# A change to a kernel

A Trainium2 kernel in raw Bass. Each change is traced through the code before it is run; then its result is given, and at the end why.

## The inputs

From the reference program:

~~~python
kernel_name = 'mk_dlrm_tower_d1_rec_r8_a5f555'
~~~

The reference program's inputs, by name, type and shape:

~~~text
dense_ctx: float32 [2048, 16]
ids: int32 [2048, 32]
tbl_0: float32 [1000, 64]
tbl_1: float32 [125000, 64]
tbl_2: float32 [1250, 64]
tbl_3: float32 [12500, 64]
tbl_4: float32 [12500, 64]
tbl_5: float32 [1250, 64]
tbl_6: float32 [1000, 64]
tbl_7: float32 [1000, 64]
tbl_8: float32 [12500, 64]
tbl_9: float32 [12500, 64]
tbl_10: float32 [125000, 64]
tbl_11: float32 [12500, 64]
tbl_12: float32 [125000, 64]
tbl_13: float32 [12500, 64]
tbl_14: float32 [1250, 64]
tbl_15: float32 [1000, 64]
tbl_16: float32 [1250, 64]
tbl_17: float32 [1250, 64]
tbl_18: float32 [12500, 64]
tbl_19: float32 [1000, 64]
tbl_20: float32 [12500, 64]
tbl_21: float32 [1000, 64]
tbl_22: float32 [1000, 64]
tbl_23: float32 [1000, 64]
tbl_24: float32 [1000, 64]
tbl_25: float32 [1000, 64]
tbl_26: float32 [1250, 64]
tbl_27: float32 [1250, 64]
tbl_28: float32 [1000, 64]
tbl_29: float32 [1000, 64]
tbl_30: float32 [1000, 64]
tbl_31: float32 [1000, 64]
W_top1: float32 [544, 512]
b_top1: float32 [512]
W_top2: float32 [512, 256]
b_top2: float32 [256]
W_top3: float32 [256, 1]
L0_rec_kernels: float32 [496, 64, 64]
~~~

## The kernel

This version passes the check below. Lines that stand in the diff are not repeated here, as marked.

~~~python
import concourse.bass as bass
from concourse import mybir
from contextlib import ExitStack
P = 128
BATCH, FIELDS, DIM = 2048, 32, 64
DENSE = 16
N1, N2 = 512, 256
COUPLES = FIELDS // 2
TILE = 512
TILES = BATCH // TILE
ROWSETS = TILE // P
GATHER_SLOTS = 4
# ... lines 13 to 18 stand in the diff
def interaction_units():
    units = []
    for i in range(FIELDS - 2, -1, -1):
        couples = list(range((i + 1) // 2 if i % 2 else i // 2, COUPLES))
        if i % 2 == 0:
            couples.reverse()
        units += [(i, m) for m in couples]
    for j in range(0, len(units), 2):
        if units[j][1] > units[j + 1][1]:
            units[j], units[j + 1] = units[j + 1], units[j]
    return units
def single(unit):
    return unit[0] == 2 * unit[1]
UNITS = interaction_units()
PAIRS = FIELDS * (FIELDS - 1) // 2
# ... lines 34 to 60 stand in the diff
    return c, 32 * q + 2 * s
def field_row(f):
# ... lines 63 to 72 stand in the diff
    ALU = mybir.AluOpType
# ... lines 74 to 84 stand in the diff
        twice = sb("twice", [P, 2, ROWSETS, 2, DIM], f32)
        sums_sb = sb("sums_sb", [P, TILE], f32)
        ids_now = sb("ids_now", [P, ROWSETS * FIELDS], i32)
        ones_strip = sb("ones_strip", [P, 62], f32)
        ident = sb("ident", [P, P], f32)
        b1_sb = sb("b1_sb", [P, J1], f32)
        b2_sb = sb("b2_sb", [P, J2], f32)
# ... lines 92 to 107 stand in the diff
        consts_made = sem("consts_made")
# ... lines 109 to 155 stand in the diff
            pool.wait_ge(ident_zeroed, 1)
            pool.affine_select(out=ident[:], in_=ident[:], compare_op=ALU.not_equal, fill=1.0, base=0,
                               pattern=[[-1, P]], channel_multiplier=1).then_inc(consts_made, 1)
            with pool.Fori(0, TILES) as t:
                pool.dma_start(ids_now[:], ids[:, bass.ds(t, 1), :].rearrange("p o n -> p (o n)")
                               ).then_inc(ids_loaded, 16)
# ... lines 162 to 178 stand in the diff
        @block.sync
        def _(sp):
# ... lines 181 to 389 stand in the diff
    from concourse.bass_utils import run_bass_kernel_spmd
    f32 = mybir.dt.float32
    nc = bacc.Bacc("TRN2", target_bir_lowering=False, num_devices=1)
    arrays = {}
    def dram_in(name, a):
        a = np.ascontiguousarray(a)
        arrays[name] = a
        return nc.dram_tensor(name, a.shape, mybir.dt.from_np(a.dtype), kind="ExternalInput").ap()
    ids = np.asarray(inputs["ids"]).reshape(TILES, ROWSETS, P, FIELDS).transpose(2, 0, 1, 3)
    ids = ids.reshape(P, TILES, ROWSETS * FIELDS)
    index = {}
    for i in range(FIELDS):
        for j in range(i + 1, FIELDS):
            index[(i, j)] = len(index)
    pair_k = np.asarray(inputs["L0_rec_kernels"])
    k = np.zeros((DIM, BLOCKS, DIM), pair_k.dtype)
    w_top1 = np.asarray(inputs["W_top1"])
    w1 = np.zeros((CHUNKS + 1, P, N1), w_top1.dtype)
    for u, (i, m) in enumerate(UNITS):
        c, row = z_row(u)
        for h in ((1,) if single((i, m)) else (0, 1)):
            k[:, 2 * u + h] = pair_k[index[(i, 2 * m + h)]]
            w1[c, row + h] = w_top1[FIELDS + index[(i, 2 * m + h)]]
    for f in range(FIELDS):
        w1[CHUNKS, field_row(f)] = w_top1[f]
    w1[CHUNKS, DENSE_ROW:DENSE_ROW + DENSE] = w_top1[FIELDS + PAIRS:]
    args = [
        dram_in("dense_t", np.asarray(inputs["dense_ctx"]).T),
        dram_in("ids", ids),
        [dram_in(f"tbl_{f}", np.asarray(inputs[f"tbl_{f}"])) for f in range(FIELDS)],
        dram_in("pair_k", k.reshape(DIM, BLOCKS * DIM)),
        dram_in("w1", w1.transpose(1, 0, 2)),
        dram_in("b1", np.asarray(inputs["b_top1"]).reshape(J1, P).T),
        dram_in("w2", np.asarray(inputs["W_top2"]).reshape(J1, P, N2).transpose(1, 0, 2)),
        dram_in("b2", np.asarray(inputs["b_top2"]).reshape(J2, P).T),
        dram_in("w3", np.asarray(inputs["W_top3"]).reshape(J2, P).T),
        nc.dram_tensor("sums", (CHUNKS + 1, P, BATCH), f32).ap(),
        nc.dram_tensor("out", (1, BATCH), f32, kind="ExternalOutput").ap(),
    ]
    tower_program(nc, *args)
    r = run_bass_kernel_spmd(nc, [arrays], core_ids=[0])
    return r.results[0]["out"].reshape(BATCH, 1)
~~~

## The check

Each version is built for the chip and then run in the instruction-level simulator with its race detector on. The run must end, and the outputs must be finite and agree with the reference within bounds. A version can fail by a data race, a semaphore race, a deadlock, NaN or inf, wrong values, a read of memory that it has not written, or a refusal by the build. The simulator fills memory that was never written with NaN and refuses most reads of bytes that still belong to an earlier tile. The race detector takes semaphore waits and drains, with what follows from them, as order. Queue order serves between TensorE's matmuls and transposes, except in the row-tile case below; on another engine it does not order a compute instruction's write after an earlier compute instruction's read, whatever the distance. It also counts as data races, when nothing orders them, two engines on one PSUM bank and 32-partition quadrant, reads included; two matmuls from different row tiles of one tiling mode into one bank and quadrant; and two Pool instructions in which different Q7 cores both read or both write the same 16 partitions, the cores being counted from each operand's start partition. A wait on an engine's compute instruction covers its earlier compute instructions. Most reads of SBUF or PSUM bytes last written under another tensor's name are refused, padding included.

## Change 1, to the kernel above

~~~diff
--- before.py
+++ after.py
@@ -13,6 +13,7 @@
 Y_SLOTS = 3
 PROD_SLOTS = 4
 QUADS = 4
+STACK_SLOTS = 4
 UNITS_PER_CHUNK = 64
 RAW_CHUNKS = 16
 RAW_SLOTS = 4
@@ -34,27 +35,52 @@
 BLOCKS = 2 * len(UNITS)
 CHUNKS = len(UNITS) // UNITS_PER_CHUNK
 RAW_BLOCKS = BLOCKS // RAW_CHUNKS
-def slot_ops():
-    ops = [("x", COUPLES - 1), ("x", COUPLES - 2)]
-    due = {}
+def plan():
+    ends = {UNITS[u][0]: u // 2 for u in range(len(UNITS))}
+    for u, (i, _) in enumerate(UNITS):
+        ends[i] = max(ends[i], u // 2)
+    begins_last = min(u for u, (i, _) in enumerate(UNITS) if i == 0) // 2
+    order = [("field", FIELDS - 1 - STACK_SLOTS)]
+    group = 0
     for j in range(len(UNITS) // 2):
-        for u in (2 * j, 2 * j + 1):
-            i = UNITS[u][0]
-            if i % 2 == 0 and i >= 4:
-                due[(i - 4) // 2] = j
-    for j in range(len(UNITS) // 2):
-        ops.append(("u", j))
-        ops += [("x", m) for m in sorted(due, reverse=True) if due[m] == j]
-    return ops
-OPS = slot_ops()
-N_OPS = len(OPS)
+        if j == begins_last:
+            order.append(("fields",))
+        order.append(("product", j))
+        order += [("field", i - STACK_SLOTS) for i in range(FIELDS - 2, STACK_SLOTS - 1, -1) if ends[i] == j]
+        if j % 2 == 1 and j >= 3:
+            order.append(("sum", group))
+            group += 1
+        for n in range(3):
+            if j == begins_last + 1 + 2 * n:
+                order.append(("next", FIELDS - 1 - n))
+    order.append(("sum", group))
+    order.append(("next", FIELDS - STACK_SLOTS))
+    return order, begins_last
+ORDER, FIELDS_AT = plan()
 N_PROD = len(UNITS) // 2
 N_GROUPS = N_PROD // 2
 GROUPS_PER_CHUNK = UNITS_PER_CHUNK // QUADS
-assert N_OPS % Y_SLOTS == 0 and N_PROD % PROD_SLOTS == 0
-assert len(UNITS) - COUPLES + len(UNITS) == PAIRS
-def op_at(kind, what):
-    return OPS.index((kind, what))
+N_Y = N_PROD + 1
+assert N_Y % Y_SLOTS == 0 and N_PROD % PROD_SLOTS == 0 and ORDER.count(("sum", N_GROUPS - 1)) == 1
+def y_at(j):
+    return j + (j >= FIELDS_AT)
+def last_use(m):
+    return max(u // 2 for u, (_, c) in enumerate(UNITS) if c == m)
+def split_places():
+    at, done = [], -1
+    for what in ORDER:
+        if what[0] == "product":
+            done = what[1]
+        elif what[0] in ("field", "next"):
+            at.append([what, done])
+    places = {}
+    for n, (what, done) in enumerate(at):
+        latest = at[n + 1][1] if n + 1 < len(at) else N_PROD - 1
+        if what[0] == "field":
+            latest = min(latest, min(u for u, (i, _) in enumerate(UNITS) if i == what[1]) // 2 - 1)
+        places.setdefault(min(done + 1, max(latest, done)), []).append(what)
+    return places
+SPLITS = split_places()
 def z_row(u):
     c, r = divmod(u, UNITS_PER_CHUNK)
     s, q = divmod(r, QUADS)
@@ -63,10 +89,14 @@
     s, q = divmod(f // 2, QUADS)
     return 32 * q + 2 * s + f % 2
 DENSE_ROW = 2 * (COUPLES // QUADS)
-EVACS = [("chunk", 0, 0), ("chunk", 1, 1), ("chunk", 2, 0), ("fields", CHUNKS, 0), ("chunk", 3, 1)]
+EVACS = [*range(CHUNKS - 1), CHUNKS, CHUNKS - 1]
 N_EVACS = len(EVACS)
 J1, J2 = N1 // P, N2 // P
-MLP = J1 + J2 + 1
+MLP_STEPS = [(layer, b, j) for layer, n in ((1, J1), (2, J2), (3, 1)) for b in range(2) for j in range(n)]
+MLP = len(MLP_STEPS)
+MLP_PASSES = TILES // 2
+def mlp_at(layer, b, j):
+    return MLP_STEPS.index((layer, b, j))
 def tower_program(nc, dense_t, ids, tables, pair_k, w1, b1, w2, b2, w3, sums, out):
     f32, f32r, i32 = mybir.dt.float32, mybir.dt.float32r, mybir.dt.int32
     ACT = mybir.ActivationFunctionType
@@ -74,11 +104,13 @@
     with ExitStack() as ctx:
         def sb(name, shape, dt):
             return ctx.enter_context(nc.sbuf_tensor(name, shape, dt))
+        def bank(name, shape):
+            return ctx.enter_context(nc.psum_tensor(name, shape, f32))
         def sem(name):
             return ctx.enter_context(nc.semaphore(name))
         k_split = sb("k_split", [P, BLOCKS, DIM], f32r)
-        x_hi = sb("x_hi", [P, 4, TILE], f32r)
-        x_lo = sb("x_lo", [P, 4, TILE], f32r)
+        x_hi = sb("x_hi", [P, STACK_SLOTS, TILE], f32r)
+        x_lo = sb("x_lo", [P, STACK_SLOTS, TILE], f32r)
         xt = sb("xt", [P, COUPLES, TILE], f32)
         prod = sb("prod", [P, PROD_SLOTS, 2 * TILE], f32)
         rows = sb("rows", [P, GATHER_SLOTS, ROWSETS, 2, DIM], f32)
@@ -92,16 +124,22 @@
         w3_sb = sb("w3_sb", [P, J2], f32)
         xt_flat = xt[:, :, :].rearrange("p m b -> p (m b)")
         raw_cols = RAW_BLOCKS * DIM
-        raw = [xt_flat[0:DIM, r * raw_cols:(r + 1) * raw_cols] for r in range(RAW_SLOTS)]
-        h_in = xt[:, 0:5, :]
-        w1_sb = xt[:, 5:10, :]
-        h1 = xt[:, 10:14, :]
-        h2 = xt[:, 14:16, :]
-        w2_sb = prod[:, 0, :].rearrange("p (k n) -> p k n", k=J1)
-        y_sb = prod[0:1, 1, 0:TILE]
-        y_banks = [ctx.enter_context(nc.psum_tensor(f"y{i}", [P, 2, TILE], f32)) for i in range(Y_SLOTS)]
-        acc = [ctx.enter_context(nc.psum_tensor(f"acc{i}", [P, TILE], f32)) for i in range(2)]
-        mlp_bank = [y_banks[b // 2][:, b % 2, :] for b in range(6)] + [acc[0][0:1, :]]
+        raw = [xt_flat[0:DIM, r * raw_cols:(r + 1) * raw_cols].rearrange("p (k e) -> p k e", e=DIM)
+               for r in range(RAW_SLOTS)]
+        prod_flat = prod[:, :, :].rearrange("p s b -> p (s b)").rearrange("p (s b) -> p s b", b=TILE)
+        rows_flat = rows[:, :, :, :, :].rearrange("p s c h d -> p (s c h d)").rearrange(
+            "p (s b) -> p s b", b=TILE)
+        w1_sb = xt[:, COUPLES - CHUNKS - 1:COUPLES, :]
+        w2_sb = twice[:, :, :, :, :].rearrange("p h c a d -> p (h c a d)").rearrange("p (k n) -> p k n", k=J1)
+        h_in_first = COUPLES - 2 * (CHUNKS + 1)
+        h_in = [xt[:, h_in_first:h_in_first + CHUNKS + 1, :], prod_flat[:, 0:CHUNKS + 1, :]]
+        h1 = [xt[:, J2:J2 + J1, :], rows_flat]
+        h2 = [xt[:, 0:J2, :], prod_flat[:, CHUNKS + 1:CHUNKS + 1 + J2, :]]
+        y_sb = [prod_flat[0:1, CHUNKS + 1 + J2, :], sums_sb[0:1, :]]
+        y_banks = [bank(f"y{i}", [P, 2, TILE]) for i in range(Y_SLOTS)]
+        acc = bank("acc", [P, TILE])
+        x_bank = bank("x_bank", [P, TILE])
+        mlp_bank = [y_banks[b // 2][:, b % 2, :] for b in range(2 * Y_SLOTS)] + [acc[:], x_bank[:]]
         ids_loaded = sem("ids_loaded")
         ident_zeroed = sem("ident_zeroed")
         strip_zeroed = sem("strip_zeroed")
@@ -109,47 +147,29 @@
         raw_loaded = [sem(f"raw_loaded{r}") for r in range(RAW_SLOTS)]
         k_high = sem("k_high")
         k_ready = sem("k_ready")
-        doubled = sem("doubled")
         pool_passed = sem("pool_passed")
         gathered = [sem(f"gathered{s}") for s in range(GATHER_SLOTS)]
+        doubled = sem("doubled")
+        transposed = sem("transposed")
+        x_copied = sem("x_copied")
+        x_split = sem("x_split")
         y_full = sem("y_full")
         y_free = sem("y_free")
-        x_copied = sem("x_copied")
-        stack_ready = sem("stack_ready")
         summed = sem("summed")
-        fields_summed = sem("fields_summed")
         acc_read = sem("acc_read")
         stored = sem("stored")
+        small_loaded = sem("small_loaded")
         weights_loaded = sem("weights_loaded")
-        small_loaded = sem("small_loaded")
-        h_loaded = sem("h_loaded")
+        h_loaded = [sem(f"h_loaded{b}") for b in range(2)]
         mlp_done = sem("mlp_done")
         mlp_read = sem("mlp_read")
-        out_stored = sem("out_stored")
+        out_stored = [sem(f"out_stored{b}") for b in range(2)]
         block = ctx.enter_context(nc.Block())
         def before(t, n):
             return (t + 1) * n
         ROWS_IN = COUPLES // GATHER_SLOTS * ROWSETS * 2 * 16
-        def double(act, t, k):
-            s = k % GATHER_SLOTS
-            act.wait_ge(gathered[s], ROWS_IN * t + (k // GATHER_SLOTS + 1) * (ROWSETS * 32))
-            for h in (1, 0):
-                nc.scalar.copy(twice[:, h, :, :, :],
-                               rows[:, s, :, h:h + 1, :].to_broadcast([P, ROWSETS, 2, DIM])).then_inc(doubled, 1)
-        def evac_after(e):
-            kind, c, _ = EVACS[e]
-            if kind == "fields":
-                return FIELDS_AT + 3
-            return (c + 1) * UNITS_PER_CHUNK // 2 + 2
-        def drain(act, t, e):
-            kind, c, bank = EVACS[e]
-            if kind == "fields":
-                act.wait_ge(fields_summed, t + 1)
-            else:
-                act.wait_ge(summed, before(t, N_GROUPS) + (c + 1) * GROUPS_PER_CHUNK)
-            act.wait_ge(stored, 16 * (t * N_EVACS + e + 1))
-            nc.scalar.copy(sums_sb[:], acc[bank][:]).then_inc(acc_read, 1)
-        FIELDS_AT = next(j for j in range(N_PROD) if UNITS[2 * j][0] == 0 or UNITS[2 * j + 1][0] == 0)
+        def nth(f):
+            return FIELDS - 1 - f
         @block.gpsimd
         def _(pool):
             pool.memset(ident[:], 0.0).then_inc(ident_zeroed, 1)
@@ -162,17 +182,17 @@
                 pool.wait_ge(ids_loaded, 16 * (t + 1))
                 pool.sem_inc(pool_passed, 1)
                 for k in range(COUPLES):
-                    m = COUPLES - 1 - k
+                    m, s = COUPLES - 1 - k, k % GATHER_SLOTS
                     pool.wait_ge(doubled, before(t, FIELDS) + 2 * (k - GATHER_SLOTS) + 2)
                     pool.sem_inc(pool_passed, 1)
                     for h in (1, 0):
                         for c in range(ROWSETS):
                             f = 2 * m + h
                             pool.indirect_dma_start(
-                                out=rows[:, k % GATHER_SLOTS, c, h, :], out_offset=None, in_=tables[f],
+                                out=rows[:, s, c, h, :], out_offset=None, in_=tables[f],
                                 in_offset=bass.IndirectOffsetOnAxis(
                                     ap=ids_now[:, c * FIELDS + f:c * FIELDS + f + 1], axis=0)
-                            ).then_inc(gathered[k % GATHER_SLOTS], 16)
+                            ).then_inc(gathered[s], 16)
                 for s in range(GATHER_SLOTS):
                     pool.wait_ge(gathered[s], before(t, ROWS_IN))
                     pool.sem_inc(pool_passed, 1)
@@ -181,209 +201,248 @@
             for r in range(RAW_CHUNKS):
                 if r >= RAW_SLOTS:
                     sp.wait_ge(k_ready, r - RAW_SLOTS + 1)
-                sp.dma_start(raw[r % RAW_SLOTS], pair_k[:, r * raw_cols:(r + 1) * raw_cols]
+                sp.dma_start(raw[r % RAW_SLOTS],
+                             pair_k[:, r * raw_cols:(r + 1) * raw_cols].rearrange("p (k e) -> p k e", e=DIM)
                              ).then_inc(raw_loaded[r % RAW_SLOTS], 16)
             sp.dma_start(b1_sb[:], b1).then_inc(small_loaded, 16)
             sp.dma_start(b2_sb[:], b2).then_inc(small_loaded, 16)
             sp.dma_start(w3_sb[:], w3).then_inc(small_loaded, 16)
-            with sp.Fori(0, TILES) as t:
-                for n, (_, c, _) in enumerate(EVACS):
-                    sp.wait_ge(acc_read, before(t, N_EVACS) + n + 1)
-                    sp.dma_start(sums[c, :, bass.ds(t * TILE, TILE)], sums_sb[:]
-                                 ).then_inc(stored, 16)
-            sp.wait_ge(y_free, (TILES + 1) * N_OPS)
-            sp.wait_ge(summed, (TILES + 1) * N_GROUPS)
-            sp.wait_ge(fields_summed, TILES)
+            def store_sums(t, n):
+                sp.wait_ge(acc_read, before(t, N_EVACS) + n + 1)
+                sp.dma_start(sums[EVACS[n], :, bass.ds(t * TILE, TILE)], sums_sb[:]).then_inc(stored, 16)
+            with sp.Fori(0, TILES - 1) as t:
+                for n in range(N_EVACS):
+                    store_sums(t, n)
+            t = TILES - 1
+            for n in range(N_EVACS - 1):
+                store_sums(t, n)
+            sp.wait_ge(transposed, TILES * FIELDS)
+            sp.dma_start(w2_sb, w2).then_inc(weights_loaded, 16)
+            sp.wait_ge(y_free, before(t, N_Y) + y_at(last_use(COUPLES - CHUNKS - 1)) + 1)
             sp.dma_start(w1_sb, w1).then_inc(weights_loaded, 16)
-            sp.dma_start(w2_sb, w2).then_inc(weights_loaded, 16)
-            sp.wait_ge(stored, 16 * (TILES * N_EVACS + 1))
-            with sp.Fori(0, TILES) as n:
-                sp.wait_ge(mlp_done, n * MLP + J1)
+            def load_h(n, b):
                 cols = bass.ds(n * TILE, TILE)
                 lo, hi = DENSE_ROW, DENSE_ROW + DENSE
-                sp.dma_start(h_in[:, 0:CHUNKS, :], sums[0:CHUNKS, :, cols].rearrange("c p b -> p c b")
-                             ).then_inc(h_loaded, 16)
-                sp.dma_start(h_in[0:lo, CHUNKS, :], sums[CHUNKS, 0:lo, cols]).then_inc(h_loaded, 16)
-                sp.dma_start(h_in[lo:hi, CHUNKS, :], dense_t[:, cols]).then_inc(h_loaded, 16)
-                sp.dma_start(h_in[hi:P, CHUNKS, :], sums[CHUNKS, hi:P, cols]).then_inc(h_loaded, 16)
-                sp.wait_ge(mlp_read, before(n, MLP) + MLP)
-                sp.dma_start(out[0:1, cols], y_sb).then_inc(out_stored, 16)
-            sp.wait_ge(out_stored, 16 * (TILES + 1))
+                sp.dma_start(h_in[b][:, 0:CHUNKS, :], sums[0:CHUNKS, :, cols].rearrange("c p b -> p c b")
+                             ).then_inc(h_loaded[b], 16)
+                sp.dma_start(h_in[b][0:lo, CHUNKS, :], sums[CHUNKS, 0:lo, cols]).then_inc(h_loaded[b], 16)
+                sp.dma_start(h_in[b][lo:hi, CHUNKS, :], dense_t[:, cols]).then_inc(h_loaded[b], 16)
+                sp.dma_start(h_in[b][hi:P, CHUNKS, :], sums[CHUNKS, hi:P, cols]).then_inc(h_loaded[b], 16)
+            sp.wait_ge(y_free, before(t, N_Y) + y_at(last_use(h_in_first)) + 1)
+            sp.wait_ge(stored, 16 * (N_EVACS + 1))
+            load_h(0, 0)
+            store_sums(t, N_EVACS - 1)
+            sp.wait_ge(summed, before(t, N_GROUPS) + N_GROUPS)
+            sp.wait_ge(stored, 16 * (TILES * N_EVACS + 1))
+            load_h(1, 1)
+            with sp.Fori(1, MLP_PASSES) as i:
+                for b in range(2):
+                    sp.wait_ge(mlp_done, i * MLP + mlp_at(1, b, J1 - 1) + 1)
+                    load_h(2 * i + b, b)
         @block.scalar
         def _(act):
             act.sem_inc(acc_read, N_EVACS)
             act.sem_inc(stored, 16)
             act.sem_inc(doubled, FIELDS)
             act.sem_inc(mlp_read, MLP)
-            act.sem_inc(out_stored, 16)
+            for b in range(2):
+                act.sem_inc(out_stored[b], 16)
+            def double(t, f):
+                k, s = nth(f) // 2, nth(f) // 2 % GATHER_SLOTS
+                act.wait_ge(gathered[s], ROWS_IN * t + (k // GATHER_SLOTS + 1) * (ROWSETS * 32))
+                nc.scalar.copy(twice[:, f % 2, :, :, :],
+                               rows[:, s, :, f % 2:f % 2 + 1, :].to_broadcast([P, ROWSETS, 2, DIM])
+                               ).then_inc(doubled, 1)
+            def copy_field(t, f):
+                act.wait_ge(transposed, FIELDS * t + nth(f) + 1)
+                if f < FIELDS - 1:
+                    nc.scalar.copy(x_hi[:, f % STACK_SLOTS, :], x_bank[:]).then_inc(x_copied, 1)
+                act.wait_ge(y_free, before(t, N_Y) - N_Y + y_at(last_use(f // 2)) + 1)
+                part = slice(DIM * (f % 2), DIM * (f % 2) + DIM)
+                nc.scalar.copy(xt[part, f // 2, :], x_bank[part, :]
+                               ).then_inc(x_copied, 1 if f < FIELDS - 1 else 2)
+            def read_sums(t, n, bank):
+                act.wait_ge(stored, 16 * (t * N_EVACS + n + 1))
+                nc.scalar.copy(sums_sb[:], bank).then_inc(acc_read, 1)
             for r in range(RAW_CHUNKS):
                 act.wait_ge(raw_loaded[r % RAW_SLOTS], 16 * (r // RAW_SLOTS + 1))
-                nc.scalar.copy(k_split[0:DIM, r * RAW_BLOCKS:(r + 1) * RAW_BLOCKS, :],
-                               raw[r % RAW_SLOTS].rearrange("p (k e) -> p k e", e=DIM)).then_inc(k_high, 1)
+                nc.scalar.copy(k_split[0:DIM, r * RAW_BLOCKS:(r + 1) * RAW_BLOCKS, :], raw[r % RAW_SLOTS]
+                               ).then_inc(k_high, 1)
+            double(0, FIELDS - 1)
+            double(0, FIELDS - 2)
             act.wait_ge(k_ready, RAW_CHUNKS)
+            for f in range(FIELDS - 1, FIELDS - 1 - STACK_SLOTS, -1):
+                copy_field(0, f)
+                double(0, f - 2)
             with act.Fori(0, TILES) as t:
-                evac = 0
-                double(act, t, 0)
-                for n, (kind, what) in enumerate(OPS):
-                    if kind == "x":
-                        m, k = what, COUPLES - 1 - what
-                        if k == 0:
-                            act.wait_ge(y_free, before(t, N_OPS))
-                        act.wait_ge(y_full, before(t, N_OPS) + n + 1)
-                        y = y_banks[n % Y_SLOTS]
-                        for h in (1, 0):
-                            part = slice(DIM * h, DIM * h + DIM)
-                            nc.scalar.copy(x_hi[:, 2 * (m % 2) + h, :], y[:, h, :]).then_inc(x_copied, 1)
-                            nc.scalar.copy(xt[part, m, :], y[part, h, :]).then_inc(x_copied, 1)
-                        if k + 1 < COUPLES:
-                            double(act, t, k + 1)
-                    elif evac < N_EVACS and evac_after(evac) == what:
-                        name, c, bank = EVACS[evac]
-                        drain(act, t, evac)
-                        evac += 1
-                while evac < N_EVACS:
-                    drain(act, t, evac)
-                    evac += 1
+                for what in ORDER:
+                    if what[0] == "field":
+                        f = what[1]
+                        copy_field(t, f)
+                        if f >= 2:
+                            double(t, f - 2)
+                        else:
+                            with act.If(t < TILES - 1):
+                                double(t + 1, f - 2 + FIELDS)
+                    elif what[0] == "next":
+                        with act.If(t < TILES - 1):
+                            copy_field(t + 1, what[1])
+                            double(t + 1, what[1] - 2)
+                    elif what[0] == "fields":
+                        act.wait_ge(y_full, before(t, N_Y) + FIELDS_AT + 1)
+                        read_sums(t, N_EVACS - 2, y_banks[FIELDS_AT % Y_SLOTS][:, 0, :])
+                    elif what[0] == "sum" and what[1] % GROUPS_PER_CHUNK == GROUPS_PER_CHUNK - 1:
+                        act.wait_ge(summed, before(t, N_GROUPS) + what[1] + 1)
+                        read_sums(t, EVACS.index(what[1] // GROUPS_PER_CHUNK), acc[:])
+            act.wait_ge(y_free, before(TILES - 1, N_Y) + N_Y)
+            act.wait_ge(summed, before(TILES - 1, N_GROUPS) + N_GROUPS)
+            act.wait_ge(stored, 16 * (TILES * N_EVACS + 1))
             act.wait_ge(small_loaded, 48)
-            with act.Fori(0, TILES) as n:
-                for j in range(J1 + J2):
-                    act.wait_ge(mlp_done, before(n, MLP) + j + 1)
-                    dst, bias = (h1[:, j, :], b1_sb[:, j:j + 1]) if j < J1 else \
-                        (h2[:, j - J1, :], b2_sb[:, j - J1:j - J1 + 1])
-                    nc.scalar.activation(dst, mlp_bank[j], ACT.Relu, bias=bias).then_inc(mlp_read, 1)
-                act.wait_ge(mlp_done, before(n, MLP) + MLP)
-                act.wait_ge(out_stored, 16 * (n + 1))
-                nc.scalar.copy(y_sb, mlp_bank[MLP - 1]).then_inc(mlp_read, 1)
+            with act.Fori(0, MLP_PASSES) as i:
+                for n, (layer, b, j) in enumerate(MLP_STEPS):
+                    act.wait_ge(mlp_done, before(i, MLP) + n + 1)
+                    src = mlp_bank[n % 8]
+                    if layer == 1:
+                        nc.scalar.activation(h1[b][:, j, :], src, ACT.Relu, bias=b1_sb[:, j:j + 1]
+                                             ).then_inc(mlp_read, 1)
+                    elif layer == 2:
+                        nc.scalar.activation(h2[b][:, j, :], src, ACT.Relu, bias=b2_sb[:, j:j + 1]
+                                             ).then_inc(mlp_read, 1)
+                    else:
+                        act.wait_ge(out_stored[b], 16 * (i + 1))
+                        nc.scalar.copy(y_sb[b], src[0:1, :]).then_inc(mlp_read, 1)
+                        act.wait_ge(mlp_read, before(i, MLP) + n + 1)
+                        act.dma_start(out[0:1, bass.ds((2 * i + b) * TILE, TILE)], y_sb[b]
+                                      ).then_inc(out_stored[b], 16)
+            for b in range(2):
+                act.wait_ge(out_stored[b], 16 * (MLP_PASSES + 1))
         @block.vector
         def _(dve):
             dve.memset(ones_strip[:], 0.0).then_inc(strip_zeroed, 1)
             dve.wait_ge(strip_zeroed, 1)
             dve.memset(ones_strip[0:DIM, 30:31], 1.0).then_inc(consts_made, 1)
             dve.memset(ones_strip[DIM:P, 31:32], 1.0).then_inc(consts_made, 1)
-            dve.sem_inc(y_free, N_OPS)
+            dve.sem_inc(y_free, N_Y)
             for r in range(RAW_CHUNKS):
-                cols = slice(r * RAW_BLOCKS, (r + 1) * RAW_BLOCKS)
+                blocks = slice(r * RAW_BLOCKS, (r + 1) * RAW_BLOCKS)
                 dve.wait_ge(k_high, r + 1)
-                nc.vector.tensor_tensor(k_split[DIM:P, cols, :],
-                                        raw[r % RAW_SLOTS].rearrange("p (k e) -> p k e", e=DIM),
-                                        k_split[0:DIM, cols, :], ALU.subtract).then_inc(k_ready, 1)
+                nc.vector.tensor_tensor(k_split[DIM:P, blocks, :], raw[r % RAW_SLOTS],
+                                        k_split[0:DIM, blocks, :], ALU.subtract).then_inc(k_ready, 1)
+            def split_field(t, f):
+                dve.wait_ge(x_copied, 2 * (FIELDS * t + nth(f)) + 2)
+                if f < FIELDS - 1:
+                    nc.vector.tensor_tensor(x_lo[:, f % STACK_SLOTS, :], x_bank[:],
+                                            x_hi[:, f % STACK_SLOTS, :], ALU.subtract).then_inc(x_split, 1)
+                else:
+                    dve.sem_inc(x_split, 1)
+            for f in range(FIELDS - 1, FIELDS - 1 - STACK_SLOTS, -1):
+                split_field(0, f)
             with dve.Fori(0, TILES) as t:
-                for n, (kind, what) in enumerate(OPS):
-                    y = y_banks[n % Y_SLOTS]
-                    if kind == "x":
-                        m, k = what, COUPLES - 1 - what
-                        for a, h in enumerate((1, 0)):
-                            dve.wait_ge(x_copied, 4 * (COUPLES * t + k) + 2 * a + 2)
-                            slot = 2 * (m % 2) + h
-                            ins = nc.vector.tensor_tensor(x_lo[:, slot, :], y[:, h, :],
-                                                          x_hi[:, slot, :], ALU.subtract)
-                            ins.then_inc(stack_ready, 1)
-                        dve.wait_ge(stack_ready, 2 * (COUPLES * t + k) + 2)
+                for j in range(N_PROD):
+                    if j == FIELDS_AT:
+                        dve.wait_ge(acc_read, before(t, N_EVACS) + N_EVACS - 1)
                         dve.sem_inc(y_free, 1)
-                    else:
-                        j = what
-                        dve.wait_ge(y_full, before(t, N_OPS) + n + 1)
-                        dve.wait_ge(summed, before(t, N_GROUPS) + (j - PROD_SLOTS) // 2 + 1)
-                        m0, m1 = UNITS[2 * j][1], UNITS[2 * j + 1][1]
-                        x = xt[:, m0:m0 + 2, :] if m1 > m0 else \
-                            xt[:, m0:m0 + 1, :].to_broadcast([P, 2, TILE])
-                        nc.vector.tensor_tensor(prod[:, j % PROD_SLOTS, :].rearrange("p (a b) -> p a b", a=2),
-                                                y[:, :, :], x, ALU.mult).then_inc(y_free, 1)
+                    dve.wait_ge(y_full, before(t, N_Y) + y_at(j) + 1)
+                    dve.wait_ge(summed, before(t, N_GROUPS) + (j - PROD_SLOTS) // 2 + 1)
+                    m0, m1 = UNITS[2 * j][1], UNITS[2 * j + 1][1]
+                    x = xt[:, m0:m0 + 2, :] if m1 > m0 else xt[:, m0:m0 + 1, :].to_broadcast([P, 2, TILE])
+                    nc.vector.tensor_tensor(prod[:, j % PROD_SLOTS, :].rearrange("p (a b) -> p a b", a=2),
+                                            y_banks[y_at(j) % Y_SLOTS][:, :, :], x, ALU.mult
+                                            ).then_inc(y_free, 1)
+                    for kind, f in SPLITS.get(j, ()):
+                        if kind == "field":
+                            split_field(t, f)
+                        else:
+                            with dve.If(t < TILES - 1):
+                                split_field(t + 1, f)
         @block.tensor
         def _(pe):
-            pe.sem_inc(y_full, N_OPS)
+            pe.sem_inc(y_full, N_Y)
             pe.sem_inc(summed, N_GROUPS)
             pe.sem_inc(mlp_done, MLP)
             pe.wait_ge(consts_made, 3)
+            def transpose_field(t, f):
+                pe.wait_ge(doubled, before(t, FIELDS) + nth(f) + 1)
+                if not (isinstance(t, int) and t == 0 and f == FIELDS - 1):
+                    pe.wait_ge(x_split, FIELDS * t + nth(f))
+                for c in range(ROWSETS):
+                    last = nc.tensor.transpose(x_bank[:, P * c:P * c + P],
+                                               twice[:, f % 2, c, :, :].rearrange("p a d -> p (a d)"), ident[:])
+                last.then_inc(transposed, 1)
+            def multiply_units(t, j, fresh):
+                y = y_banks[y_at(j) % Y_SLOTS]
+                pe.wait_ge(y_free, before(t, N_Y) + y_at(j) - Y_SLOTS + 1)
+                for a in range(2):
+                    u = 2 * j + a
+                    i = UNITS[u][0]
+                    if i in fresh:
+                        fresh.discard(i)
+                        pe.wait_ge(x_split, FIELDS * t + nth(i) + 1)
+                    if 2 * u % RAW_BLOCKS == 0:
+                        pe.wait_ge(k_ready, 2 * u // RAW_BLOCKS + 1)
+                    k_unit = k_split[:, 2 * u:2 * u + 2, :].rearrange("p a e -> p (a e)")
+                    for x, first in ((x_hi, True), (x_lo, False)):
+                        last = nc.tensor.matmul(y[:, a, :], k_unit, x[:, i % STACK_SLOTS, :],
+                                                start=first, stop=not first)
+                last.then_inc(y_full, 1)
             def sum_group(t, g):
                 c, s = divmod(g, GROUPS_PER_CHUNK)
-                bank = acc[c % 2]
                 if s == 0:
-                    e = next(e for e, x in enumerate(EVACS) if x[:2] == ("chunk", c))
-                    same = [a for a in range(e) if EVACS[a][2] == EVACS[e][2]]
-                    prev = same[-1] if same else \
-                        max(a for a in range(N_EVACS) if EVACS[a][2] == EVACS[e][2]) - N_EVACS
-                    pe.wait_ge(acc_read, before(t, N_EVACS) + prev + 1)
-                pe.wait_ge(y_free, before(t, N_OPS) + op_at("u", 2 * g + 1) + 1)
+                    pe.wait_ge(acc_read, before(t, N_EVACS) + c)
+                pe.wait_ge(y_free, before(t, N_Y) + y_at(2 * g + 1) + 1)
                 for q in range(QUADS):
                     last = nc.tensor.matmul(
-                        bank[32 * q:32 * q + 32, :], ones_strip[:, 30 - 2 * s:62 - 2 * s],
+                        acc[32 * q:32 * q + 32, :], ones_strip[:, 30 - 2 * s:62 - 2 * s],
                         prod[:, (2 * g + q // 2) % PROD_SLOTS, (q % 2) * TILE:(q % 2 + 1) * TILE],
                         start=s == 0, stop=s == GROUPS_PER_CHUNK - 1)
                 last.then_inc(summed, 1)
             def sum_fields(t):
-                pe.wait_ge(stack_ready, 2 * COUPLES * (t + 1))
-                pe.wait_ge(acc_read, before(t, N_EVACS) + 3)
+                pe.wait_ge(x_split, FIELDS * t + nth(0) + 1)
+                pe.wait_ge(y_free, before(t, N_Y) + FIELDS_AT - Y_SLOTS + 1)
                 for s in range(COUPLES // QUADS):
                     for q in range(QUADS):
-                        last = nc.tensor.matmul(acc[0][32 * q:32 * q + 32, :],
+                        last = nc.tensor.matmul(y_banks[FIELDS_AT % Y_SLOTS][32 * q:32 * q + 32, 0, :],
                                                 ones_strip[:, 30 - 2 * s:62 - 2 * s],
                                                 xt[:, QUADS * s + q, :],
                                                 start=s == 0, stop=s == COUPLES // QUADS - 1)
-                last.then_inc(fields_summed, 1)
+                last.then_inc(y_full, 1)
+            for f in range(FIELDS - 1, FIELDS - 1 - STACK_SLOTS, -1):
+                transpose_field(0, f)
             with pe.Fori(0, TILES) as t:
-                seen = set()
-                next_group = 0
-                for n, (kind, what) in enumerate(OPS):
-                    y = y_banks[n % Y_SLOTS]
-                    if kind == "u" and what == FIELDS_AT:
+                fresh = set(range(FIELDS - 1))
+                for what in ORDER:
+                    if what[0] == "field":
+                        transpose_field(t, what[1])
+                    elif what[0] == "next":
+                        with pe.If(t < TILES - 1):
+                            transpose_field(t + 1, what[1])
+                    elif what[0] == "product":
+                        multiply_units(t, what[1], fresh)
+                    elif what[0] == "sum":
+                        sum_group(t, what[1])
+                    else:
                         sum_fields(t)
-                    slot_free = before(t, N_OPS) + n - Y_SLOTS + 1
-                    if kind == "x":
-                        m, k = what, COUPLES - 1 - what
-                        pe.wait_ge(y_free, slot_free)
-                        for h in (1, 0):
-                            pe.wait_ge(doubled, before(t, FIELDS) + 2 * k + 2 - h)
-                            for c in range(ROWSETS):
-                                last = nc.tensor.transpose(
-                                    y[:, h, P * c:P * c + P],
-                                    twice[:, h, c, :, :].rearrange("p a d -> p (a d)"), ident[:])
-                        last.then_inc(y_full, 1)
-                        continue
-                    j = what
-                    pe.wait_ge(y_free, slot_free)
-                    for a in range(2):
-                        u = 2 * j + a
-                        i, m = UNITS[u]
-                        if i not in seen:
-                            seen.add(i)
-                            k = COUPLES - 1 - i // 2
-                            pe.wait_ge(stack_ready, 2 * (COUPLES * t + k) + (1 if i % 2 else 2))
-                        pe.wait_ge(k_ready, 2 * u // RAW_BLOCKS + 1)
-                        k_unit = k_split[:, 2 * u:2 * u + 2, :].rearrange("p a e -> p (a e)")
-                        slot = 2 * (i // 2 % 2) + i % 2
-                        nc.tensor.matmul(y[:, a, :], k_unit, x_hi[:, slot, :], start=True, stop=False)
-                        last = nc.tensor.matmul(y[:, a, :], k_unit, x_lo[:, slot, :], start=False, stop=True)
-                    last.then_inc(y_full, 1)
-                    if j % 2 == 1 and j >= 3:
-                        sum_group(t, next_group)
-                        next_group += 1
-                while next_group < N_GROUPS:
-                    sum_group(t, next_group)
-                    next_group += 1
-            pe.wait_ge(y_free, (TILES + 1) * N_OPS)
-            pe.wait_ge(acc_read, (TILES + 1) * N_EVACS)
+            pe.wait_ge(y_free, before(TILES - 1, N_Y) + N_Y)
             pe.wait_ge(weights_loaded, 32)
             pe.wait_ge(small_loaded, 48)
-            with pe.Fori(0, TILES) as n:
-                pe.wait_ge(h_loaded, 64 * (n + 1))
-                for j in range(J1):
-                    pe.wait_ge(mlp_read, n * MLP + j + 1)
-                    for c in range(CHUNKS + 1):
-                        last = nc.tensor.matmul(mlp_bank[j], w1_sb[:, c, j * P:(j + 1) * P], h_in[:, c, :],
-                                                start=c == 0, stop=c == CHUNKS)
+            with pe.Fori(0, MLP_PASSES) as i:
+                for n, (layer, b, j) in enumerate(MLP_STEPS):
+                    if layer == 1 and j == 0:
+                        pe.wait_ge(h_loaded[b], 64 * (i + 1))
+                    elif layer == 2 and j == 0:
+                        pe.wait_ge(mlp_read, before(i, MLP) + mlp_at(1, b, J1 - 1) + 1)
+                    elif layer == 3:
+                        pe.wait_ge(mlp_read, before(i, MLP) + mlp_at(2, b, J2 - 1) + 1)
+                    if n == 6:
+                        pe.wait_ge(acc_read, before(TILES - 1, N_EVACS) + N_EVACS)
+                    held = n - 8 if n >= 8 else max(x for x in range(MLP) if x % 8 == n) - MLP
+                    pe.wait_ge(mlp_read, before(i, MLP) + held + 1)
+                    w, x, k = ((w1_sb, h_in, CHUNKS + 1), (w2_sb, h1, J1), (None, h2, J2))[layer - 1]
+                    dst = mlp_bank[n % 8] if layer < 3 else mlp_bank[n % 8][0:1, :]
+                    for c in range(k):
+                        lhs = w3_sb[:, c:c + 1] if layer == 3 else w[:, c, j * P:(j + 1) * P]
+                        last = nc.tensor.matmul(dst, lhs, x[b][:, c, :], start=c == 0, stop=c == k - 1)
                     last.then_inc(mlp_done, 1)
-                pe.wait_ge(mlp_read, before(n, MLP) + J1)
-                for j in range(J2):
-                    for c in range(J1):
-                        last = nc.tensor.matmul(mlp_bank[J1 + j], w2_sb[:, c, j * P:(j + 1) * P], h1[:, c, :],
-                                                start=c == 0, stop=c == J1 - 1)
-                    last.then_inc(mlp_done, 1)
-                pe.wait_ge(mlp_read, before(n, MLP) + J1 + J2)
-                for c in range(J2):
-                    last = nc.tensor.matmul(mlp_bank[MLP - 1], w3_sb[:, c:c + 1], h2[:, c, :],
-                                            start=c == 0, stop=c == J2 - 1)
-                last.then_inc(mlp_done, 1)
 def kernel(**inputs):
     import numpy as np
     import concourse.bacc as bacc
~~~

### Trace

1. Hunks in order.
   - Constants: `STACK_SLOTS = 4`.
   - Planning: `plan()`, `ORDER`, `FIELDS_AT`, `N_Y = N_PROD + 1`, `y_at`, `last_use`, `SPLITS`; `EVACS` becomes chunk numbers; MLP becomes 14 steps over two batches.
   - Buffers: `twice`, `rows`, `prod`, `sums_sb` gain MLP views. PSUM: three 2-bank `y`, `acc`, `x_bank`.
   - Semaphores: `transposed`, `x_split`, `h_loaded[b]`, `out_stored[b]`; `stack_ready` and `fields_summed` go.
   - Pool: only a local `s`.
   - SP: last tile peeled, weight and h loads brought forward.
   - ACT, DVE, PE: transposes go through `x_bank`, the next tile's first four fields are prefetched, and the MLP runs over 8 banks.

2. Counts. For each i from 30 to 0, couples run to 15. Even i gives 16 - i/2 and odd i gives 16 - (i+1)/2. Even i sums to 1+...+16 = 136, odd i to 1+...+15 = 120, so there are 256 units. `N_PROD` = 128, `N_Y` = 129 = 3·43, `N_GROUPS` = 64, `CHUNKS` = 4, `N_EVACS` = 5, `BLOCKS` = 512 and `RAW_BLOCKS` = 32. The asserts on divisibility hold.

3. `plan()`. Row i=0 has 16 units, 240..255, so `begins_last` = 120. At j=120 comes ("fields",). "next" falls at j=121, 123, 125 for f=31, 30, 29, and the last one is 28. Sums start at j=3 with group 0, so j=127 yields group 62, and the tail adds 63. The count assert holds. "field" entries start with 27; each row end i=30..4 then adds 26..0. All 32 fields are covered: four early, 28 in order.

4. Do two rows end at one j, or does a field miss its consumer? Row 30 is unit 0, row 29 unit 1, and row 28 units 2-3. Rows 30 and 29 both end at j=0, giving fields 26 and 25 after product 0. Row 27 is units 4-5, row 26 units 6-8, row 25 units 9-11. Row 28 ends at j=1 and row 27 at j=2. Field 27 precedes product 0 and is used at j=2. Row 26 begins at j=3; row 25 starts at u=9, j=4.

   A swap inside a pair can cross rows. It alters only the order within j, and `ends` and `min` count by j.

5. Stack slots: field f overwrites slot f%4, last used by f+4. `copy_field` writes `x_hi` after `transposed`. The wait on `y_free` at `last_use(f//2)` is placed after the `x_hi` copy. What guards `x_hi` against row f+4's matmuls? The transpose of f follows product `ends[f+4]` in PE order, and `transposed` on its last instruction covers PE's earlier matmuls, since a wait on an engine's compute instruction covers its earlier compute instructions. Field 27's slot 3 belongs to field 31, which has no `x_hi`. In the previous tile slot 3 was used by row 3, done earlier. `x_lo` is written by DVE after `x_copied`, which follows `transposed`, so this also closes.

6. Prefetched 30, 29, 28 take slots 2, 1, 0 while rows 2, 1, 0 of tile t are finishing. Row 2 has 15 units, ending at 240-16-15-1 = 224 or before, so slot 2 is free at j=123. Row 1 has 15 units, 225..239, and its pair at j=119 ends before j=125. Row 0 uses slot 0 to j=127, and field 28 is transposed after sum 63. Each is ordered by PE position.

7. `xt` overwrite: couple m of the next tile versus its readers, DVE products and `sum_fields`. `copy_field(t+1, 31)` waits for `y_free` ≥ before(t+1)-129+y_at(last_use(15))+1 = (t+1)·129+y_at+1, which is product `last_use(15)` of tile t. Row 0 is even and reversed, so couple 15 comes first: units 240 and 241 are 15 and 14, swapped to ascending. Thus `last_use(15)` = 120. The `sum_fields` read of `xt` sits in PE before product 120, so y_full of 120 covers it; DVE waits y_full and then increments y_free. This is ordered.

   Field 28 needs couple 14, also 120. For field 27 at the next tile, couple 13, `last_use` = 121. Does row 0 read couple 0 last, at 127? Yes; fields 1 and 0 of the next tile come much later.

8. Could ACT block on that wait while DVE needs ACT? "next 31" follows product 121, and ACT needs y_free for product 120. DVE's product 120 needs PE and `summed`. At `FIELDS_AT`, DVE waits `acc_read` before(t,5)+4, the "fields" read (index 3 of EVACS [0,1,2,4,3]). Starting credit is 5, so 5(t+1)+4 is right. ACT reads sums with `stored` ≥ 16(5t+4), which SP supplies after storing n=2. Chunk 2's read is at group 47, j=97. No cycle.

9. y ring. `sum_fields` is entry 120, bank 120%3 = 0, and product j≥120 is entry j+1. The PE wait for entry n is 129(t+1)+n-2, meaning entries up to n-3 are done. y_free is incremented only by DVE in entry order, with `sem_inc` placed before product 120. Does DVE's `sem_inc` run ahead of product 119's completion? Its preceding `wait_ge(acc_read)` needs y_full for entry 120; that says nothing of product 119 finishing. At 129(t+1)+120 a waiter could see 119 real increments plus the `sem_inc`. The waiter of entry 122 needs the count 129(t+1)+120: satisfied either by products 0..119 or by 0..118 plus the fields increment. Entry 122 writes bank 122%3 = 2, held by entry 119.

   Is product 119 thus unprotected? The baseline preceded its `sem_inc(y_free)` by `wait_ge(stack_ready)`, DVE's own instruction, which covered earlier products. Here what precedes the increment is `acc_read`, reached through ACT's wait on `y_full` of entry 120. PE's wait before entry 120 is y_free 129(t+1)+118, which is products 0..117. So nothing on that chain requires product 119.

10. Does the `sem_inc` carry engine order? The Trainium skill on PSUM says sequencer-only semaphore instructions wait only for dispatch of earlier engine instructions, not completion, so the increment can fire while the engine still works. Product 119's increment is engine-attached. So two increments, product 119's and the `sem_inc`, are mutually unordered on one semaphore, with waits at 120 (PE's `multiply_units(121)`) able to be met by either. Could a Bass-level wait order them indirectly? DVE waits next on `y_full` for product 120 (entry 121), whose PE wait is count 119, products 0..118. None follows product 119.

    ACT-side help: `read_sums` "fields" needs only y_full and `stored`. `summed` before product 119 concerns earlier groups. In timing, the fields path takes a PE burst plus an ACT copy, so 119 probably ends first, but a detector judges by order.

11. Other `sem_inc`s. In `split_field`, `sem_inc(x_split, 1)` for f=31 precedes DVE `x_split` increments of 30. Preceding DVE split increments for the earlier tile: field 0 split before product rows of 0. Field 31 of t+1 needs `x_copied`, after `transposed` of 31, whose PE wait is x_split ≥ 32(t+1), all earlier splits. That one closes. Yet `x_bank` reuse: transpose of 30 waits x_split for 31, set after the `x_copied` wait; ordered.

12. n%8 for n=6 is `acc`, n=7 `x_bank`; `held` for n<8 is n+8 if ≤13, else n, minus `MLP`. PE waits y_free total before starting and `acc_read` at n=6. `w2_sb` sits in `twice`, loaded after `transposed` ≥ 128, so PE reads are complete. `w1_sb` is couples 11..15, and `h_in[0]` couples 6..10. The SP waits name `last_use(11)` and `last_use(6)`, later in row 0 than the couples above, so loads follow their readers; product 122's y_free count lies beyond entry 120. `prod` is loaded after all `summed`. `rows_flat` 4·512 columns matches `h1`.

13. Weighing: slots, `xt`, `x_bank` and the MLP aliases trace to closing waits. The fault forecast is step 10: at entry 120 the bare `sem_inc(y_free, 1)` is not ordered after product 119's increment, so PE's wait of 129(t+1)+120 can be met by different increments, first in tile 0. The consequent write to `y2` could also overlap product 119's read, but the ambiguous count is met at the semaphore itself. A semaphore race is the forecast.

Verdict before the run: it fails with a semaphore race (chance of passing: 22 in 100).

### Result

The version failed with a semaphore race.

~~~text
SemaphoreRace: DVE (I-2247) increments semaphore 120:y_free from 249 to 250 and is not ordered after PE (I-3894)'s wait for it >= 248, which can be met by DVE (I-2236) (incremented it to 248) and also by this update: on hardware the wait may pass after either.
~~~

## Trying a fix

Steps 9 and 10 found it. In tile 0, I-2236 is product 118, I-2247 the bare `sem_inc(y_free, 1)`, and PE's 248 the wait in `multiply_units(120)`, one wait earlier than step 10 named. DVE must await products 0..119, 129(t+1)+120, before that increment.

~~~diff
--- before.py
+++ after.py
@@ -342,4 +342,5 @@
                     if j == FIELDS_AT:
                         dve.wait_ge(acc_read, before(t, N_EVACS) + N_EVACS - 1)
+                        dve.wait_ge(y_free, before(t, N_Y) + FIELDS_AT)
                         dve.sem_inc(y_free, 1)
                     dve.wait_ge(y_full, before(t, N_Y) + y_at(j) + 1)
~~~

The new wait asks for 249 in tile 0, which only product 119 can complete, so the fields increment follows every increment that PE's waits for 248 and 249 count. No deadlock should come of it: product 119 needs only entry 119 and earlier sums. The `x_split` increment for field 31 already follows all earlier splits. The remaining risk is a fault in the prefetch branches or MLP aliases that this race hid; steps 11 and 12 found none. Chance of passing: 85 in 100.

The patched version passed the check.

The pass confirms that the added wait cures the reported race; the patched version was not run on a chip. DVE now waits for product 119's completion before the fields increment and product 120, giving up dispatch behind it. In the forecast, "needs only entry 119 and earlier sums" is false: product 119 also stands behind DVE's earlier waits, such as those on `x_copied`, which were there already. No other printed place needs the same mend.

## Why change 1 failed

An increment that a wait did not count is safe when it is ordered after the wait, or after the increments the wait counted; the bare one was neither. The Trainium skill's PSUM page ties a completion signal to the producing engine instruction. Before the change, the wait on `stack_ready`, raised by DVE's later subtracts, covered the earlier products.

On a chip nothing forbids the early overwrite, but the chain is long; whether it ever wins is not run.

The trace in hindsight. Steps 9 and 10 decided it.

Step 4 is false in "A swap inside a pair can cross rows": two units of one pair that belong to different rows always have the same couple, and the swap needs unequal ones. Its finding stands.

Step 6 is false in "240-16-15-1 = 224": that sum is 208; row 2 ends at unit 255-16-15 = 224, so its finding stands.

Step 10 is false in "whose PE wait is count 119, products 0..118": that wait can also be met by products 0..117 plus the bare increment. It is the wait reported.

Step 13 therefore places the first fault one wait too late, at "129(t+1)+120"; product 118 is exposed too. The race at that later wait is not reported.

Step 10's "119 probably ends first" is a guess about timing, which the result does not settle for a chip.

To carry over. When a bare semaphore increment joins a counter that engine instructions also raise, take each wait that it could help to meet without being counted, not only the last. Show that the bare increment is ordered after that wait, or after the increments that the wait counts. A wait placed before the bare increment, which proves the pending increments done, is one way to get the second.
